# A change to a kernel

A Trainium2 kernel in raw Bass. Each change is traced through the code before it is run; then its result is given, and at the end why.

## The inputs

The reference program's inputs, by name, type and shape:

~~~text
L0_attn_x: float32 [16, 1024, 256]
L0_attn_ln_gamma: float32 [256]
L0_attn_ln_beta: float32 [256]
L0_attn_Wq: float32 [256, 256]
L0_attn_bq: float32 [256]
L0_attn_Wk: float32 [256, 256]
L0_attn_bk: float32 [256]
L0_attn_Wv: float32 [256, 256]
L0_attn_bv: float32 [256]
L0_attn_Wo: float32 [256, 256]
L0_attn_bo: float32 [256]
L0_ffn_combine_weights: float32 [2048, 8]
L0_ffn_top_idx: int32 [512, 8]
L0_ffn_W1: float32 [8, 256, 1024]
L0_ffn_b1: float32 [8, 1024]
L0_ffn_W2: float32 [8, 1024, 256]
L0_ffn_b2: float32 [8, 256]
L0_c: float32 [16, 256]
L0_wmod: float32 [256, 1536]
~~~

## The kernel

This version passes the check below. Parts that the changes do not touch are left out, as marked.

~~~python
from contextlib import ExitStack
import concourse.bass as bass
import numpy as np
from concourse import mybir
F32 = mybir.dt.float32
BF16 = mybir.dt.bfloat16
I32 = mybir.dt.int32
U32 = mybir.dt.uint32
ALU = mybir.AluOpType
ACT = mybir.ActivationFunctionType
AX = mybir.AxisListType
P = 128
HEADS = 16
NG = 4
HG = HEADS // NG
DMA = 16
EPS = 1e-5
NMOD = 7
M_SA, M_CA1, M_A2, M_GA, M_SB, M_CB1, M_GB = range(NMOD)
# ... lines 20 to 22 left out
def wait_apart(eng, sem, value):
    eng.wait_ge(sem, value)
    eng.nop(nofuse=True)
def reuse(eng, sem, value):
    if not isinstance(value, int) or value > 0:
        eng.wait_ge(sem, value)
# ... lines 29 to 33 left out
def build(nc, a, out):
    x = a["L0_attn_x"]
    B, L, D = x.shape
    DH = D // HEADS
    T = L // P
    KC = D // P
    ROWS = len(Q_TERMS) * DH
    _, E, = a["L0_ffn_combine_weights"].shape
    SEL = a["L0_ffn_combine_weights"].shape[0]
    C = a["L0_ffn_top_idx"].shape[0]
    FF = a["L0_ffn_W1"].shape[2]
    SB = SEL // L
    assert (DH, KC, ROWS) == (16, 2, 96) and L == 1024 and B % 2 == 0 and SEL == SB * L
    mods_d = nc.dram_tensor("mods", [B, NMOD, D], F32, kind="Internal").ap()
    bias_d = nc.dram_tensor("bias_parts", [3, 3 * D], BF16, kind="Internal").ap()
    out_bias_d = nc.dram_tensor("out_bias_parts", [B, 3, D], BF16, kind="Internal").ap()
    b2_d = nc.dram_tensor("b2_parts", [3, E * D], BF16, kind="Internal").ap()
    resid_d = nc.dram_tensor("resid", [B, P, T, D], F32, kind="Internal").ap()
    q_d = nc.dram_tensor("q_parts", [B, NG, 3, DH * HG, L], BF16, kind="Internal").ap()
# ... lines 53 to 58 stand in the diff
    with ExitStack() as outer:
        keep = lambda n, s, d: outer.enter_context(nc.sbuf_tensor(n, s, d))
        ident = keep("ident", [P, P], F32)
        mask = keep("mask", [P, 512], F32)
        rope = keep("rope", [P, T, 2 * DH], F32)
        w_all = keep("w_all", [P, KC, 3 * D], F32)
        wo = keep("wo", [P, KC, D], F32)
        bias3 = keep("bias3", [3, 3 * D], BF16)
        ones3 = keep("ones3", [3, P], BF16)
# ... lines 68 to 75 stand in the diff
    KC = D // P
    E = tok_d.shape[1] - D
    T = rope.shape[1]
    scale = (D // HEADS) ** -0.5
    with ExitStack() as ctx:
        sb = lambda n, s, d: ctx.enter_context(nc.sbuf_tensor(n, s, d))
        sem = lambda n: ctx.enter_context(nc.semaphore(n))
# ... lines 83 to 93 left out
        rows = sb("rows", [B, NMOD, D], F32)
        sign = sb("sign", [B, 2, D], F32)
        size = sb("size", [B, 2, D], F32)
        ob = sb("ob", [B, D], F32)
# ... lines 98 to 115 left out
        stored = sem("p0_stored")
        reload = sem("p0_reload")
        block = ctx.enter_context(nc.Block())
# ... lines 119 to 140 left out
        def _(sp):
            for dst, src in loads:
                sp.dma_start(dst, src).then_inc(loaded, DMA)
            with nc.allow_non_contiguous_dma("one column per contraction chunk"):
                for dst, src in small:
                    sp.dma_start(dst, src).then_inc(loaded, DMA)
                sp.dma_start(tok_d[:, D:D + E], a["L0_ffn_combine_weights"]).then_inc(comb, DMA)
            sp.wait_ge(rows_done, 1)
            sp.dma_start(mods_d, rows[:, :, :]).then_inc(stored, DMA)
            sp.dma_start(out_bias_d, ob3[:, :, :]).then_inc(stored, DMA)
            sp.wait_ge(rows_done, 2)
            sp.dma_start(bias_d.rearrange("(o k) n -> o k n", o=1), beff3[:, :, :]).then_inc(stored, DMA)
            sp.wait_ge(rows_done, 3)
            sp.dma_start(b2_d.rearrange("(o k) n -> o k n", o=1), b2p[:, :, :]).then_inc(stored, DMA)
            sp.wait_ge(stored, 4 * DMA)
            sp.wait_ge(comb, DMA)
            sp.dma_start(bias3[:, :], bias_d).then_inc(reload, DMA)
            sp.wait_ge(reload, DMA)
        @block.scalar
        def _(act):
            act.wait_ge(loaded, LOADED)
            nc.scalar.activation(e[:, :], c[:, :], ACT.Exp, scale=-1.0).then_inc(exp_done, 1)
        @block.tensor
        def _(pe):
            pe.wait_ge(loaded, LOADED)
            pe.wait_ge(silu_done, 1)
            for k in range(KC):
                last = pe.transpose(ps[:, 0, k * B:(k + 1) * B], silu[:, k * P:(k + 1) * P], ident[0:B, 0:B])
            last.then_inc(silu_t_done, 1)
            pe.wait_ge(silu_t_copied, 1)
            for n in range(3):
                for k in range(KC):
                    last = pe.matmul(ps[0:B, 1 + n, :], silu_t[:, k, :], wmod[:, k, n * 512:(n + 1) * 512],
                                     start=(k == 0), stop=(k == KC - 1))
            last.then_inc(mod_done, 1)
            for bank, lo, hi in ((4, 0, 2 * D), (5, 2 * D, 3 * D)):
                for k in range(KC):
                    last = pe.matmul(ps[0:1, bank, 0:hi - lo], beta[:, k:k + 1], w_raw[:, k, lo:hi],
                                     start=(k == 0), stop=(k == KC - 1))
            last.then_inc(bias_done, 1)
        @block.vector
        def _(dve):
# ... lines 183 to 192 left out
            dve.tensor_tensor(silu[:, :], c[:, :], e[:, :], ALU.mult).then_inc(silu_done, 1)
# ... lines 194 to 215 left out
            split3(dve, link, ob[:, :], ob3[:, 0, :], ob_rest[:, :], ob3[:, 1, :], ob3[:, 2, :]).then_inc(rows_done, 1)
# ... lines 217 to 224 left out
def phase1(nc, x, ps, ident, rope, w_all, bias3, ones3, mods_d, resid_d, q_d, k_d, v_d):
    B, L, D = x.shape
    T = L // P
    KC = D // P
# ... lines 229 to 231 left out
    PS_X, PS_QK, PS_V, PS_T = 0, 2, 4, 6
    with ExitStack() as ctx:
        sb = lambda n, s, d: ctx.enter_context(nc.sbuf_tensor(n, s, d))
        sem = lambda n: ctx.enter_context(nc.semaphore(n))
        pair = lambda n: (sem(n + "0"), sem(n + "1"))
# ... lines 237 to 241 left out
        res = sb("res", [P, 2, T, D], F32)
# ... lines 243 to 277 left out
        block = ctx.enter_context(nc.Block())
# ... lines 279 to 298 left out
        def _(sp):
            def load(bt):
                b, half, p = bt
                reuse(sp, r_done, b * T - T)
                reuse(sp, h_done, b * T - T)
                sp.dma_start(xin[:, p], x[b].rearrange("(t p) d -> p t d", p=P)).then_inc(x_in[p], DMA)
                sp.dma_start(mods[:, p], mods_d[b, 0:3, :].partition_broadcast(P)) \
                  .then_inc(mod_in[p], DMA)
# ... lines 307 to 310 left out
            def store(bt):
                b, half, p = bt
                sp.wait_ge(v_copied, b * T + T)
                for g in range(NG):
                    sp.dma_start(v_d[b, g], v_st[:, p, g].rearrange("p t n -> p (t n)")).then_inc(v_stored[p], DMA)
                sp.wait_ge(mid_done, b * T + T)
                sp.wait_ge(lo_done, b * T + T)
                for which, dst in enumerate((q_d, k_d)):
                    for g in range(NG):
                        for part in range(3):
                            sp.dma_start(dst[b, g, part],
                                         stage[64 * (g % 2):64 * (g % 2) + 64, p, part, 2 * which + g // 2, :]) \
                              .then_inc(stage_stored[p], DMA)
            def step(it, n, loads=True):
# ... lines 325 to 346 left out
        def _(dve):
# ... lines 348 to 379 left out
            def front_xn(bt):
                b, half, p = bt
                dve.wait_ge(sdh_done, b + 1)
                dve.reciprocal(rsh[:, p, :], sd[:, 1, :]).then_inc(rsh_done, 1)
                dve.wait_ge(rsh_done, b + 1)
                reuse(dve, xt_done, b * T - T)
                for t in range(T):
                    dve.tensor_scalar(xn[:, p, t, :], h[:, p, t, :], agh[:, p, t, 0:1], rsh[:, p, t:t + 1],
                                      ALU.subtract, ALU.mult).then_inc(xn_done, 1)
            def rotate(bt, t):
# ... lines 390 to 396 left out
                bank = ps[:, PS_QK + s, :]
                dve.tensor_tensor(view(m1[:, s, :]), view(bank), tab(0), ALU.mult)
                dve.tensor_tensor(view(m2[:, s, :]), view(bank), tab(1), ALU.mult).then_inc(rope_mul, 1)
                dve.wait_ge(rope_mul, b * T + t + 1)
                reuse(dve, qt_done, b * T + t - 1)
                src = lambda y: y[:, s, :].rearrange("p (a h i e) -> p a h i e", a=8, h=HG, e=2)
                dst = qr[:, s, :].rearrange("p (a i e h) -> p a h i e", a=8, h=HG, e=2)
# ... lines 404 to 449 left out
        def _(act):
# ... lines 451 to 469 left out
            def copy_v(bt, t):
# ... lines 471 to 474 left out
                dst = v_st[:, p, :, t, :].rearrange("p g (h n) -> p g h n", h=HG)[:, :, :, 0:D // HEADS]
                nc.scalar.copy(dst, ps[:, PS_V + t % 2, 0:D].rearrange("p (g h n) -> p g h n", g=NG, h=HG)) \
                  .then_inc(v_copied, 1)
            def high(bt, t):
# ... lines 479 to 482 left out
                nc.scalar.copy(stage[:, p, 0, :, t * P:(t + 1) * P],
                               ps[:, PS_T + t % 2, :].rearrange("p (a n) -> p a n", a=4)).then_inc(hi_done, 1)
# ... lines 485 to 524 left out
        def _(pool):
            def scaled(bt, t):
# ... lines 527 to 531 left out
                pool.tensor_tensor(h[:, p, t, :], h1[:, p, t, :], mods[:, p, M_CA1, :], ALU.mult).then_inc(h_mul, 1)
                pool.wait_ge(h_mul, b * T + t + 1)
                pool.tensor_tensor(h[:, p, t, :], h[:, p, t, :], mods[:, p, M_SA, :], ALU.add).then_inc(h_done, 1)
            def residual(bt, t):
# ... lines 536 to 538 left out
                pool.tensor_tensor(res[:, p, t, :], h1[:, p, t, :], mods[:, p, M_A2, :], ALU.mult).then_inc(r_mul, 1)
                pool.wait_ge(r_mul, b * T + t + 1)
                pool.tensor_tensor(res[:, p, t, :], res[:, p, t, :], xin[:, p, t, :], ALU.add).then_inc(r_done, 1)
# ... lines 542 to 567 left out
        def _(pe):
# ... lines 569 to 575 left out
            def project(bt, t):
                b, half, p = bt
                pe.wait_ge(xt_copied, b * T + t + 1)
                reuse(pe, rope_mul, b * T + t - 1)
                for bank, lo, hi, done in ((PS_QK + t % 2, 0, QK, qk_done), (PS_V + t % 2, QK, 3 * D, v_done)):
                    if bank >= PS_V:
                        reuse(pe, v_copied, b * T + t - 1)
                    o = ps[:, bank, 0:hi - lo]
                    pe.matmul(o, ones3[:, :], bias3[:, lo:hi], start=True, stop=False)
                    for k in range(KC):
                        ins = pe.matmul(o, x_t[:, t % 2, k, :], w_all[:, k, lo:hi], start=False, stop=(k == KC - 1))
                    ins.then_inc(done, 1)
# ... lines 588 to 594 left out
            def both(fr, bk, first=False, more=True):
                if first:
                    turn_x(bk, 0)
                for t in range(T):
                    if t + 1 < T:
                        turn_x(bk, t + 1)
                    project(bk, t)
                    if t >= 1:
                        turn_qk(bk, t - 1)
                    elif not first:
                        turn_qk(before(bk), T - 1)
# ... lines 606 to 613 stand in the diff
    HALF = L // 2
    PIECES = []
    for c in range(2):
        block = lambda j, at: (j, at, max(j * P, c * HALF), (c + 1) * HALF - max(j * P, c * HALF))
        PIECES += [(c, [block(j, 0)]) for j in range(4 * c + 1)]
        PIECES += [(c, [block(4 * c + 1, 0), block(4 * c + 3, 384)]), (c, [block(4 * c + 2, 0)])]
    diag = lambda piece: piece[1][0][0] >= 4 * piece[0]
    width = lambda piece: sum(w for _, _, _, w in piece[1])
# ... lines 622 to 639 left out
    TURN = 4
    SLOTS.insert(TURN, None)
    NS = len(SLOTS)
    NR = NS - 1
    real = lambda s: s - (s > TURN)
    FILLS = []
    for s, slot in enumerate(SLOTS):
        FILLS += [(s, 0), (s, 1)]
# ... lines 648 to 653 stand in the diff
    with ExitStack() as ctx:
        sb = lambda n, s, d: ctx.enter_context(nc.sbuf_tensor(n, s, d))
        sem = lambda n: ctx.enter_context(nc.semaphore(n))
        many = lambda n, k: [sem(f"{n}{i}") for i in range(k)]
        q = sb("q_rows", [P, UNITS, HG, L], BF16)
        k = sb("k_rows", [P, UNITS, HG, L], BF16)
        v = sb("v_rows", [P, UNITS, T, HG, 2 * DH], F32)
        prob = sb("prob", [P, RING, HG, 512], F32)
        unit_b = sb("unit_b", [P, P], BF16)
        mask_b = sb("mask_b", [P, P], BF16)
        mx = sb("mx", [P, 2, HG, T], F32)
        mx0 = sb("mx0", [P, 2, HG, 4], F32)
# ... lines 666 to 671 stand in the diff
        turned = sem("p2_turned")
        max_done = sem("p2_max_done")
        m_hi, m_left, m_mid = sem("p2_m_hi"), sem("p2_m_left"), sem("p2_m_mid")
        m_parts, m_saved = sem("p2_m_parts"), sem("p2_m_saved")
# ... lines 676 to 683 stand in the diff
            b, g, u = un
            return (b, g - 1, u - 1) if g else (b - 1, NG - 1, u - 1)
        def bank(g, n):
            return (n + g) % BANKS
        def earlier(u, g, n, per):
            return u * per + (n + 1 - BANKS if g or n else 0)
        assert NEXP % BANKS == 1
        def steps(eng, prologue, step, epilogue=lambda: None):
            prologue()
            for u in range(B * NG):
                step(unit(0, u), unit(0, u + AHEAD) if u + AHEAD < B * NG else None)
            epilogue()
        @block.sync
        def _(sp):
            def load(un):
                b, g, u = un
                row = lambda d, part, n: d[b, g, part:part + n].rearrange("s (d h) t -> (s d) h t", h=HG)
                for dst, src in (
                    (q[0:48, g], row(q_d, 0, 3)), (q[48:80, g], row(q_d, 0, 2)), (q[80:96, g], row(q_d, 0, 1)),
                    (k[0:16, g], row(k_d, 0, 1)), (k[16:32, g], row(k_d, 0, 1)), (k[32:48, g], row(k_d, 0, 1)),
                    (k[48:64, g], row(k_d, 1, 1)), (k[64:80, g], row(k_d, 1, 1)), (k[80:96, g], row(k_d, 2, 1)),
                ):
                    sp.dma_start(dst, src).then_inc(qk_in[g], DMA)
                sp.dma_start(v[:, g].rearrange("p t h n -> p (t h n)"), v_d[b, g]).then_inc(v_in[g], DMA)
            def maxima(un):
                b, g, u = un
                sp.wait_ge(m_parts, u + 1)
                sp.dma_start(max_d[g].rearrange("s r n -> r s n"), m3[:, g % 2]).then_inc(m_saved, DMA)
                sp.wait_ge(m_saved, u * DMA + DMA)
                sp.dma_start(q[ROWS:AUG, g].rearrange("s h t -> s (h t)"), max_d[g].rearrange("s r n -> s (r n)")) \
                  .then_inc(m_in[g], DMA)
            def store(un, c):
# ... lines 716 to 721 stand in the diff
                maxima(unit(0, 0))
            def step(un, ahead):
                b, g, u = un
                final = isinstance(b, int) and b == LAST
                if not (isinstance(b, int) and b == 0 and g == 0):
                    was = prior(un)
                    if not (final and g):
# ... lines 729 to 741 stand in the diff
            def select(un, i):
                b, g, u = un
                wait_apart(pool, exp_done, u * NEXP + (i + 1) * HG)
                for _, at, _, _ in PIECES[i][1]:
                    own = prob[:, (g * NPC + i) % RING, :, at:at + P]
                    pool.affine_select(out=own, in_=own, compare_op=ALU.is_ge, fill=0.0, base=0,
                                       pattern=[[0, HG], [1, P]], channel_multiplier=-1).then_inc(sel_done, 1)
            def parts(un):
                b, g, u = un
                rest = m_rest[:, g % 2, :]
                wait_apart(pool, m_left, u + 1)
# ... lines 753 to 771 stand in the diff
                b, g, u = un
                dve.wait_ge(a_free, u * NR + NR)
                late = mx[:, g % 2, :, 4:8]
                dve.tensor_tensor(late, late, mx0[:, g % 2], ALU.max).then_inc(max_done, 1)
            def negate(un):
                b, g, u = un
                hi, src = m3[:, g % 2, 0, :], ps[0:HG * T, PS_A + 2 * (TURN % 2), 0:P]
                dve.wait_ge(turned, u + 1)
                reuse(dve, m_saved, u * DMA - DMA)
                dve.tensor_scalar(hi, src, -1.0, None, ALU.mult).then_inc(m_hi, 1)
                dve.wait_ge(m_hi, u + 1)
                dve.scalar_tensor_tensor(m_rest[:, g % 2, :], src, -1.0, hi, ALU.mult, ALU.subtract).then_inc(m_left, 1)
            def largest(un, s):
                b, g, u = un
                at = PS_A + 2 * (s % 2)
# ... lines 787 to 789 left out
                if per == 4:
                    src = ps[:, at:at + 2, :].rearrange("p b (r n) -> p b r n", r=4)
                    dst = m[:, :, 0:8:4].rearrange("p h t -> p t h")
                elif per == 2:
                    src = ps[:, at:at + 2, :].rearrange("p b (r n) -> p (b r) n", r=2)
                    dst = m[:, :, i]
                else:
# ... lines 797 to 823 stand in the diff
                b, g, u = un
                act.wait_ge(pv_done, u * NPC + (FIRST_HALF if c == 0 else NPC))
                reuse(act, o_stored[c], u * DMA)
                nc.scalar.copy(o_sb[:, c, :], ps[:, PS_O, :]).then_inc(o_copied, 1)
            def exp(un, i):
                b, g, u = un
                w = width(PIECES[i])
                for h in range(HG):
                    n = i * HG + h
                    act.wait_ge(b_ready, u * NEXP + n + 1)
                    if h == 0:
                        reuse(act, pv_done, u * NPC + i - RING + 1)
                    src = ps[:, PS_B + bank(g, n), 0:w]
                    nc.scalar.activation(prob[:, (g * NPC + i) % RING, h, 0:w], src, ACT.Exp).then_inc(exp_done, 1)
            def step(un, ahead, first=False):
                for i in range(NPC):
                    if i == LAG and not first:
                        copy_out(prior(un), 1)
                    if i == LAG + FIRST_HALF:
                        copy_out(un, 0)
                    exp(un, i)
            for u in range(B * NG):
                step(unit(0, u), None, first=(u == 0))
            copy_out(unit(LAST, NG - 1), 1)
        @block.tensor
        def _(pe):
            def fill(un, n, first=False):
                b, g, u = un
                s, half = FILLS[n]
# ... lines 853 to 865 stand in the diff
                for r, (h, i, col, k0, w) in enumerate(todo):
                    ins = pe.matmul(ps[:, at, col:col + w], q[0:ROWS, g, h, i * P:(i + 1) * P],
                                    k[0:ROWS, g, h, k0:k0 + w], start=(r == 0), stop=True, skip_group_check=True)
                h, i, col, k0, w = todo[0]
                if k0 + w == (i + 1) * P:
                    per = len(todo)
                    own = ps[:, at, :].rearrange("p (r n) -> p r n", r=per)[:, :, w - P:w]
                    ins = pe.matmul(own, unit_b[:, :], mask_b[:, :].rearrange("p (o n) -> p o n", o=1)
                                    .to_broadcast([P, per, P]), start=False, stop=True, skip_group_check=True)
                if half == 1:
                    ins.then_inc(a_ready, 1)
            def turn_max(un):
                b, g, u = un
# ... lines 879 to 884 stand in the diff
                if n == 0:
                    pe.wait_ge(m_in[g], b * DMA + DMA)
                reuse(pe, exp_done, earlier(u, g, n, NEXP))
                for j, at, q0, w in PIECES[i][1]:
                    ins = pe.matmul(ps[:, PS_B + bank(g, n), at:at + w], k[0:AUG, g, h, j * P:(j + 1) * P],
                                    q[0:AUG, g, h, q0:q0 + w], start=True, stop=True)
                ins.then_inc(b_ready, 1)
            def weigh(un, i):
# ... lines 893 to 899 left out
                pe.wait_ge(exp_done, u * NEXP + (i + 1) * HG)
# ... lines 901 to 909 left out
            def prologue():
# ... lines 911 to 914 left out
                pe.wait_ge(ones_set, NG)
            def step(un, ahead, first=False):
                for i in range(NPC):
                    for h in range(HG):
                        scores_for_exp(un, i, h)
                        n = i * HG + h
                        if ahead is not None and n < len(FILLS):
                            fill(ahead, n)
# ... lines 923 to 928 stand in the diff
                        weigh(prior(un), NPC + i - LAG)
            prologue()
            for u in range(B * NG):
# ... lines 932 to 1060 stand in the diff
    E = W - D
    C = a["L0_ffn_top_idx"].shape[0]
    FF = a["L0_ffn_W1"].shape[2]
    KC, CT, FT, NT = D // P, C // P, FF // P, SEL // P
    PER_B = NT // SB
    PS_X, PS_H, PS_Y, PS_S, PS_I = 0, 2, 4, 6, 7
    YR = 8
    assert SB == 2
    with ExitStack() as ctx:
        sb = lambda n, s, d: ctx.enter_context(nc.sbuf_tensor(n, s, d))
        sem = lambda n: ctx.enter_context(nc.semaphore(n))
        pair = lambda n: (sem(n + "0"), sem(n + "1"))
        x2 = sb("x2_all", [P, NT, D], F32)
# ... lines 1074 to 1092 left out
        first = sb("first", [P, E * CT], F32)
# ... lines 1094 to 1100 left out
        gate = sb("gate4", [P, 2, D], F32)
# ... lines 1102 to 1120 left out
        block = ctx.enter_context(nc.Block())
# ... lines 1122 to 1124 left out
        def _(sp):
            sp.dma_start(x2[:, :, :], sum_d[0:SEL].rearrange("(n p) d -> p n d", p=P)).then_inc(x_in, DMA)
            for b in range(SB):
                sp.dma_start(mods[:, b], mods_d[b, M_SB:M_GB + 1, :].partition_broadcast(P)) \
                  .then_inc(loaded, DMA)
            with nc.allow_non_contiguous_dma("a few indices per row"):
                sp.dma_start(idx[:, :, :], a["L0_ffn_top_idx"].rearrange("(c p) e -> p c e", p=P)).then_inc(loaded, DMA)
                sp.dma_start(spare[:, :], a["const_iota"][0:P].rearrange("(p o) -> p o", o=1)).then_inc(loaded, DMA)
            sp.dma_start(b1r[:, :], a["L0_ffn_b1"].rearrange("e (f p) -> (e f) p", p=P)).then_inc(loaded, DMA)
            sp.dma_start(b2[:, :], b2_d).then_inc(loaded, DMA)
            def weights(e):
                if e >= 2:
                    sp.wait_ge(y_done, (e - 1) * CT)
                sp.dma_start(w1[:, e % 2], a["L0_ffn_W1"][e].rearrange("(k p) f -> p k f", p=P)).then_inc(w_in[e % 2], DMA)
                sp.dma_start(w2[:, e % 2], a["L0_ffn_W2"][e].rearrange("(f p) d -> p f d", p=P)).then_inc(w_in[e % 2], DMA)
            for e in range(2):
                weights(e)
            sp.wait_ge(spare_set, 1)
            sp.dma_start(sum_d[SEL:SEL + P], y[:, 0, :]).then_inc(spare_in, DMA)
            sp.wait_ge(h_done, NT)
            sp.dma_start(tok_d[:, 0:D].rearrange("(n p) d -> p n d", p=P), h2[:, :, :]).then_inc(h_stored, DMA)
            for e in range(2, E):
                weights(e)
            sp.wait_ge(added, DMA * E * CT)
            sp.dma_start(out[0:SB].rearrange("b (n p) d -> (b n) (p d)", p=NT),
                         sum_d[0:SEL].rearrange("(n p) d -> n (p d)", p=NT)).then_inc(moved, DMA)
            sp.wait_ge(moved, DMA)
        @block.gpsimd
        def _(pool):
# ... lines 1154 to 1160 left out
            def add(e, c):
# ... lines 1162 to 1167 left out
                pool.indirect_dma_start(
                    sum_d, bass.IndirectOffsetOnAxis(ap=dest[:, n:n + 1].bitcast(U32), axis=0),
                    ys[:, n % YR, :], None, compute_op=ALU.add).then_inc(added, DMA)
            pool.memset(y[:, 0, :], 0.0).then_inc(spare_set, 1)
            pool.wait_ge(loaded, DMA * NLOAD)
            for i, n in enumerate(range(BY_DVE, NT)):
                b = n // PER_B
                pool.wait_ge(xn_done, i + 1)
                pool.tensor_tensor(h2[:, n, :], h2[:, n, :], mods[:, b, 1, :], ALU.mult).then_inc(h_mul, 1)
                pool.wait_ge(h_mul, i + 1)
                pool.tensor_tensor(h2[:, n, :], h2[:, n, :], mods[:, b, 0, :], ALU.add).then_inc(h_done, 1)
# ... lines 1179 to 1188 left out
        def _(dve):
# ... lines 1190 to 1199 left out
            dve.reciprocal(rs[:, :], sd[:, :]).then_inc(rs_done, 1)
# ... lines 1201 to 1205 left out
            for n in range(BY_DVE):
                dve.wait_ge(xn_done, NT - BY_DVE + n + 1)
                dve.tensor_tensor(h2[:, n, :], h2[:, n, :], mods[:, n // PER_B, 1, :], ALU.mult).then_inc(v_mul, 1)
            for n in range(BY_DVE):
                dve.wait_ge(v_mul, n + 1)
                dve.tensor_tensor(h2[:, n, :], h2[:, n, :], mods[:, n // PER_B, 0, :], ALU.add).then_inc(h_done, 1)
            dve.tensor_copy(idxf[:, :].rearrange("p (e c) -> p e c", e=E), idx[:, :, :].rearrange("p c e -> p e c")) \
               .then_inc(idx_ready, 1)
            dve.tensor_scalar(later[:, :], mask[:, 384:512], 0.0, None, ALU.is_lt).then_inc(chain, 1)
# ... lines 1215 to 1217 left out
            dve.tensor_scalar(second[:, :], idxf[:, :], float(SEL // SB), None, ALU.is_ge).then_inc(chain, 1)
            dve.tensor_scalar(first[:, :], idxf[:, :], float(SEL // SB), None, ALU.is_lt).then_inc(chain, 1)
            dve.tensor_scalar(away[:, :], idxf[:, :], -1.0, spare[:, :], ALU.mult, ALU.add).then_inc(chain, 1)
            dve.wait_ge(chain, 5)
            dve.tensor_scalar(away[:, :], away[:, :], float(SEL), None, ALU.add).then_inc(chain, 1)
            def repeats(e):
# ... lines 1224 to 1231 left out
                dve.tensor_tensor(twice[:, :, :], same[:, e % 2],
                                  later[:, :].rearrange("p (o n) -> p o n", o=1).to_broadcast([P, CT, P]),
                                  ALU.mult).then_inc(twice_done, 1)
# ... lines 1235 to 1239 left out
                dve.tensor_tensor(again[:, own], again[:, own], away[:, own], ALU.mult).then_inc(dest_chain, 1)
                dve.wait_ge(dest_chain, 3 * e + 2)
                dve.tensor_tensor(again[:, own], again[:, own], idxf[:, own], ALU.add).then_inc(dest_chain, 1)
                dve.wait_ge(dest_chain, 3 * e + 3)
                dve.tensor_copy(dest[:, own], again[:, own]).then_inc(dest_done, 1)
            def gate_rows(n):
# ... lines 1246 to 1250 left out
                dve.scalar_tensor_tensor(gate[:, n % 2, :], mods[:, 0, 2, :], first[:, n:n + 1], gate1[:, n % 2, :],
                                         ALU.mult, ALU.add).then_inc(gate_done, 1)
            for e in range(E):
                for c in range(CT):
# ... lines 1255 to 1257 left out
                    dve.tensor_copy(gx_t[:, :, c * P:(c + 1) * P],
                                    ps[:, PS_X + c % 2, 0:D].rearrange("p (k n) -> p k n", k=KC)).then_inc(gt_copied, 1)
                repeats(e)
                for c in range(CT):
# ... lines 1262 to 1269 left out
                    dve.scalar_tensor_tensor(y[:, n % 2, :], ps[:, PS_Y + c % 2, 0:D], gx[:, e % 2, c, D + e:D + e + 1],
                                             gate[:, n % 2, :], ALU.mult, ALU.mult).then_inc(y_scaled, 1)
        @block.scalar
        def _(act):
            act.wait_ge(ag_done, 1)
            nc.scalar.activation(sd[:, :], ag[:, :, 1], ACT.Sqrt, bias=eps[:, :]).then_inc(sd_done, 1)
            act.wait_ge(b1_copied, 1)
            def take(n):
                act.wait_ge(s_done, n + 1)
                if n >= YR:
                    act.wait_ge(added, DMA * (n - YR + 1))
                nc.scalar.copy(ys[:, n % YR, :], ps[:, PS_S, 0:D]).then_inc(s_copied, 1)
            for e in range(E):
                for f in range(FT):
                    n = e * FT + f
                    act.wait_ge(hid_done, n + 1)
                    if f == 0 and e >= 1:
                        act.wait_ge(y_done, e * CT)
                    nc.scalar.activation(hid[:, f, :], ps[:, PS_H + f % 2, :], ACT.Gelu_apprx_tanh,
                                         bias=b1[:, n:n + 1]).then_inc(act_done, 1)
                    if f == 0 and e >= 1:
                        take(e * CT - 1)
                for c in range(CT - 1):
                    take(e * CT + c)
            take(E * CT - 1)
        @block.tensor
        def _(pe):
# ... lines 1297 to 1371 left out
def kernel(**inputs):
# ... lines 1373 to 1380 left out
    B, L, D = arrays['L0_attn_x'].shape
# ... lines 1382 to 1388 left out
~~~

## The check

Each version is built for the chip and then run in the instruction-level simulator with its race detector on. The run must end, and the outputs must be finite and agree with the reference within bounds. A version can fail by a data race, a semaphore race, a deadlock, NaN or inf, wrong values, a read of memory that it has not written, or a refusal by the build. The simulator fills memory that was never written with NaN and refuses most reads of bytes that still belong to an earlier tile. The race detector takes semaphore waits and drains, with what follows from them, as order. Queue order serves between TensorE's matmuls and transposes, except in the row-tile case below; on another engine it does not order a compute instruction's write after an earlier compute instruction's read, whatever the distance. It also counts as data races, when nothing orders them, two engines on one PSUM bank and 32-partition quadrant, reads included; two matmuls from different row tiles of one tiling mode into one bank and quadrant; and two Pool instructions in which different Q7 cores both read or both write the same 16 partitions, the cores being counted from each operand's start partition. A wait on an engine's compute instruction covers its earlier compute instructions. Most reads of SBUF or PSUM bytes last written under another tensor's name are refused, padding included.

## Change 1, to the kernel above

~~~diff
--- before.py
+++ after.py
@@ -53,6 +53,7 @@
     k_d = nc.dram_tensor("k_parts", [B, NG, 3, DH * HG, L], BF16, kind="Internal").ap()
     v_d = nc.dram_tensor("v_ones", [B, NG, P, T * HG * 2 * DH], F32, kind="Internal").ap()
     max_d = nc.dram_tensor("neg_max", [NG, 3, HG * T, P], BF16, kind="Internal").ap()
+    rec_d = nc.dram_tensor("rec_den", [2, HEADS, L], F32, kind="Internal").ap()
     att_d = nc.dram_tensor("att", [B, NG, P, L], F32, kind="Internal").ap()
     tok_d = nc.dram_tensor("tok_rows", [SEL, D + E], F32, kind="Internal").ap()
     sum_d = nc.dram_tensor("sum_rows", [SEL + P, D], F32, kind="Internal").ap()
@@ -68,8 +69,8 @@
         ps = outer.enter_context(nc.psum_tensor("ps", [P, 8, 512], F32))
         phase0(nc, a, ps, ident, mask, rope, w_all, wo, bias3, ones3, mods_d, bias_d, out_bias_d, b2_d, tok_d)
         phase1(nc, x, ps, ident, rope, w_all, bias3, ones3, mods_d, resid_d, q_d, k_d, v_d)
-        phase2(nc, B, L, ps, ident, mask, q_d, k_d, v_d, max_d, att_d)
-        phase3(nc, B, L, D, ps, ident, wo, ones3, mods_d, out_bias_d, resid_d, att_d, sum_d, out)
+        phase2(nc, B, L, D, ps, ident, mask, wo, ones3, mods_d, out_bias_d, resid_d, q_d, k_d, v_d, max_d, att_d, rec_d,
+               sum_d, out)
         phase4(nc, a, SB, ps, ident, mask, ones3, mods_d, b2_d, tok_d, sum_d, out)
 def phase0(nc, a, ps, ident, mask, rope, w_all, wo, bias3, ones3, mods_d, bias_d, out_bias_d, b2_d, tok_d):
     B, _, D = mods_d.shape
@@ -606,8 +607,11 @@
                 if fr is not None:
                     turn_x(fr, 0)
             run(pe, lambda fr: None, both, lambda bk: turn_qk(bk, T - 1))
-def phase2(nc, B, L, ps, ident, mask, q_d, k_d, v_d, max_d, att_d):
+def phase2(nc, B, L, D, ps, ident, mask, wo, ones3, mods_d, out_bias_d, resid_d, q_d, k_d, v_d, max_d, att_d, rec_d,
+           sum_d, out):
     T = L // P
+    KC = D // P
+    SB = (sum_d.shape[0] - P) // L
     DH = q_d.shape[3] // HG
     ROWS = len(Q_TERMS) * DH
     AUG = ROWS + 3
@@ -648,6 +652,8 @@
     assert NS % 2 == 0 and len(FILLS) <= NEXP
     NLD = 9
     PS_A, PS_B, PS_O = 0, 4, 7
+    PS_OUT = PS_A + 1
+    PS_TAIL = (PS_A + 1, PS_A + 3)
     BANKS = 3
     UNITS = NG
     AHEAD = 2
@@ -666,6 +672,14 @@
         m_rest = sb("m_rest", [HG * T, 2, P], F32)
         m3 = sb("m3", [HG * T, 2, 3, P], BF16)
         o_sb = sb("o_sb", [P, 2, HALF], F32)
+        num = sb("num", [P, 2, KC, L], F32)
+        rec_b = sb("rec_b", [P, KC, L], F32)
+        den = sb("den", [P, P], F32)
+        rec = sb("rec", [P, P], F32)
+        res = sb("res_b", [P, 2, T, D], F32)
+        gate = sb("gate_b", [P, 2, D], F32)
+        ob = sb("ob_b", [3, 2, D], BF16)
+        wg = sb("wg", [P, 2, KC, D], F32)
         qk_in, v_in, m_in = many("p2_qk_in", UNITS), many("p2_v_in", UNITS), many("p2_m_in", UNITS)
         ones_set, consts = sem("p2_ones_set"), sem("p2_consts")
         a_ready, a_free = sem("p2_a_ready"), sem("p2_a_free")
@@ -676,8 +690,18 @@
         b_ready, exp_done, sel_done = sem("p2_b_ready"), sem("p2_exp"), sem("p2_sel")
         pv_done, o_copied = sem("p2_pv"), sem("p2_o_copied")
         o_stored = many("p2_o_stored", 2)
+        num_in, den_in, res_in, small_in = many("p2_num_in", 2), sem("p2_den_in"), many("p2_res_in", 2), many("p2_small_in", 2)
+        rec_done, rec_saved, rec_in = sem("p2_rec"), sem("p2_rec_saved"), sem("p2_rec_in")
+        att_ready, wg_done = sem("p2_att_ready"), sem("p2_wg")
+        out_done, x2_done, x2_stored = sem("p2_out"), sem("p2_x2"), many("p2_x2_stored", 2)
         block = ctx.enter_context(nc.Block())
         LAST = B - 1
+        BEHIND = 6
+        PAIRS = T // 2
+        JOBS = B * PAIRS
+        assert PAIRS == NG and TURN % 2 == 0
+        def job_of(u):
+            return u - BEHIND if u >= BEHIND else None
         def unit(b, n):
             return b + n // NG, n % NG, b * NG + n
         def prior(un):
@@ -716,6 +740,33 @@
                 b, g, u = un
                 wait_apart(sp, o_copied, u * 2 + c + 1)
                 sp.dma_start(att_d[b, g, :, c * HALF:(c + 1) * HALF], o_sb[:, c, :]).then_inc(o_stored[c], DMA)
+            def fetch(b):
+                p, half = b % 2, b // 2
+                for c in range(2):
+                    sp.wait_ge(o_stored[c], (b + 1) * NG * DMA)
+                rows = att_d[b].rearrange("g (h n) t -> (g h) n t", h=HG)
+                reuse(sp, rec_done, b)
+                sp.dma_start(den[:, :], rows[:, DH, :].rearrange("h (x t) -> h x t", t=P)).then_inc(den_in, DMA)
+                reuse(sp, out_done, (b - 1) * PAIRS)
+                for k in range(KC):
+                    sp.dma_start(num[:, p, k, :], rows[8 * k:8 * k + 8, 0:DH, :]).then_inc(num_in[p], DMA)
+                sp.dma_start(gate[:, p], mods_d[b, M_GA, :].partition_broadcast(P)).then_inc(small_in[p], DMA)
+                sp.dma_start(ob[:, p], out_bias_d[b]).then_inc(small_in[p], DMA)
+                reuse(sp, x2_stored[p], half * DMA)
+                sp.dma_start(res[:, p], resid_d[b]).then_inc(res_in[p], DMA)
+            def save_reciprocals(b):
+                sp.wait_ge(rec_done, b + 1)
+                sp.dma_start(rec_d[b % 2].rearrange("h (x t) -> (h x) t", t=P), rec[:, :]).then_inc(rec_saved, DMA)
+            def spread_reciprocals(b):
+                sp.wait_ge(rec_saved, b * DMA + DMA)
+                reuse(sp, att_ready, b * PAIRS)
+                for k in range(KC):
+                    src = rec_d[b % 2, 8 * k:8 * k + 8, :].rearrange("h (o t) -> h o t", o=1).to_broadcast([8, DH, L])
+                    sp.dma_start(rec_b[:, k, :], src).then_inc(rec_in, DMA)
+            def store_rows(b):
+                sp.wait_ge(x2_done, (b + 1) * PAIRS)
+                dst = sum_d[b * L:(b + 1) * L] if b < SB else out[b]
+                sp.dma_start(dst.rearrange("(t p) d -> p t d", p=P), res[:, b % 2]).then_inc(x2_stored[b % 2], DMA)
             def prologue():
                 for n in range(UNITS):
                     load(unit(0, n))
@@ -729,13 +780,26 @@
                         wait_apart(sp, pv_done, was[2] * NPC + NPC)
                         load(unit(was[0], was[1] + NG))
                     store(was, 1)
+                if g == 1 and b >= 1:
+                    save_reciprocals(b - 1)
                 if not (final and g == NG - 1):
                     maxima(unit(b, g + 1))
+                if g == 0 and b >= 1:
+                    fetch(b - 1)
+                if g == 1 and b >= 1:
+                    spread_reciprocals(b - 1)
                 store(un, 0)
+                if g == 2 and b >= 2:
+                    store_rows(b - 2)
             def epilogue():
                 store(unit(LAST, NG - 1), 1)
-                for c in range(2):
-                    sp.wait_ge(o_stored[c], B * NG * DMA)
+                fetch(LAST)
+                save_reciprocals(LAST)
+                spread_reciprocals(LAST)
+                store_rows(LAST - 1)
+                store_rows(LAST)
+                for p in range(2):
+                    sp.wait_ge(x2_stored[p], DMA * (B // 2))
             steps(sp, prologue, step, epilogue)
         @block.gpsimd
         def _(pool):
@@ -753,19 +817,28 @@
                 pool.tensor_copy(m3[:, g % 2, 1, :], rest).then_inc(m_mid, 1)
                 pool.wait_ge(m_mid, u + 1)
                 pool.tensor_tensor(m3[:, g % 2, 2, :], rest, m3[:, g % 2, 1, :], ALU.subtract).then_inc(m_parts, 1)
+            def normalise(b):
+                pool.wait_ge(num_in[b % 2], (b // 2 + 1) * KC * DMA)
+                pool.wait_ge(rec_in, (b + 1) * KC * DMA)
+                for r in range(PAIRS):
+                    at = slice(r * 2 * P, (r + 1) * 2 * P)
+                    pool.tensor_tensor(num[:, b % 2, :, at], num[:, b % 2, :, at], rec_b[:, :, at], ALU.mult) \
+                        .then_inc(att_ready, 1)
             def step(un, ahead):
                 for i in range(NPC):
                     if diag(PIECES[i]):
                         select(un, i)
                     if i == 3 and ahead is not None:
                         parts(prior(ahead))
+                    if i == 6 and un[1] == 1 and un[0] >= 1:
+                        normalise(un[0] - 1)
                 if ahead is None and un[1] == NG - AHEAD:
                     parts(unit(LAST, NG - 1))
             def prologue():
                 for g in range(NG):
                     pool.memset(k[ROWS:P, g], 1.0).then_inc(ones_set, 1)
                 parts(unit(0, 0))
-            steps(pool, prologue, step)
+            steps(pool, prologue, step, lambda: normalise(LAST))
         @block.vector
         def _(dve):
             def finish(un):
@@ -797,27 +870,55 @@
                     src = ps[:, at:at + 2, 0:w]
                     dst = mx0[:, g % 2, h:h + 2, i - 4] if i >= 4 and k0 == 0 else m[:, h:h + 2, i]
                 dve.tensor_reduce(dst, src, AX.X, ALU.max).then_inc(a_free, 1)
-            def whole(un, first=False):
+            def invert(b):
+                dve.wait_ge(den_in, b * DMA + DMA)
+                reuse(dve, rec_saved, b * DMA)
+                dve.reciprocal(rec[:, :], den[:, :]).then_inc(rec_done, 1)
+            def gated(b):
+                dve.wait_ge(small_in[b % 2], (b // 2 + 1) * (2 * DMA))
+                reuse(dve, out_done, (b - 1) * PAIRS)
+                for k in range(KC):
+                    ins = dve.tensor_tensor(wg[:, b % 2, k, :], wo[:, k, :], gate[:, b % 2, :], ALU.mult)
+                ins.then_inc(wg_done, 1)
+            def add_rows(j, bank):
+                b, r = j // PAIRS, j % PAIRS
+                rows = res[:, b % 2, 2 * r:2 * r + 2, :]
+                dve.wait_ge(res_in[b % 2], (b // 2 + 1) * DMA)
+                dve.wait_ge(out_done, j + 1)
+                dve.tensor_tensor(rows, ps[:, bank, :].rearrange("p (r n) -> p r n", r=2), rows, ALU.add) \
+                   .then_inc(x2_done, 1)
+            def whole(un, now=None, first=False):
                 for s in range(NS):
-                    if s == 2 and not first:
+                    if now is not None and now[1] == 1 and now[0] >= 1 and s == 5:
+                        invert(now[0] - 1)
+                    if now is not None and now[1] == 1 and now[0] >= 1 and s == 12:
+                        gated(now[0] - 1)
+                    if un is not None and s == 2 and not first:
                         finish(prior(un))
-                    if s != TURN:
+                    if un is not None and s != TURN:
                         largest(un, s)
-                    elif not first:
+                    elif un is not None and not first:
                         negate(prior(un))
+                    if s == TURN and now is not None and job_of(now[2]) is not None:
+                        add_rows(job_of(now[2]), PS_OUT)
             def prologue():
                 for n in range(AHEAD):
                     whole(unit(0, n), first=(n == 0))
             def step(un, ahead):
-                if ahead is not None:
-                    whole(ahead)
-                elif un[1] == NG - AHEAD:
+                if ahead is None and un[1] == NG - AHEAD:
                     final = unit(LAST, NG - 1)
                     finish(final)
                     negate(final)
+                whole(ahead, now=un)
+            def epilogue():
+                for j in range(JOBS - BEHIND, JOBS):
+                    if j == LAST * PAIRS:
+                        invert(LAST)
+                        gated(LAST)
+                    add_rows(j, PS_TAIL[j % 2])
             dve.tensor_copy(unit_b[:, :], ident[:, :]).then_inc(consts, 1)
             dve.tensor_copy(mask_b[:, :], mask[:, 384:512]).then_inc(consts, 1)
-            steps(dve, prologue, step)
+            steps(dve, prologue, step, epilogue)
         @block.scalar
         def _(act):
             def copy_out(un, c):
@@ -853,13 +954,18 @@
                 at = PS_A + 2 * (s % 2) + half
                 if n == 0:
                     pe.wait_ge(qk_in[g], b * (DMA * NLD) + DMA * NLD)
+                j = job_of(u - AHEAD)
                 if s == TURN:
                     if not first and half == 0:
                         pe.wait_ge(a_free, u * NR + s - 1)
                         turn_max(prior(un))
+                    if half == 1 and j is not None:
+                        project(j, PS_OUT)
                     return
                 if half == 0 and s - 2 == TURN:
                     reuse(pe, m_left, u)
+                    if j is not None:
+                        pe.wait_ge(x2_done, j + 1)
                 elif half == 0:
                     reuse(pe, a_free, u * NR + (real(s - 2) + 1 if s >= 2 else s - 1))
                 todo = SLOTS[s][half]
@@ -879,6 +985,19 @@
                 pe.wait_ge(max_done, u + 1)
                 pe.transpose(ps[0:HG * T, PS_A + 2 * (TURN % 2), 0:P], mx[:, g % 2].rearrange("p h t -> p (h t)"),
                              ident[:, :]).then_inc(turned, 1)
+            def project(j, bank):
+                b, r = j // PAIRS, j % PAIRS
+                if r == 0:
+                    pe.wait_ge(wg_done, b + 1)
+                    pe.wait_ge(small_in[b % 2], (b // 2 + 1) * (2 * DMA))
+                pe.wait_ge(att_ready, j + 1)
+                for t in (2 * r, 2 * r + 1):
+                    o = ps[:, bank, (t % 2) * D:(t % 2) * D + D]
+                    pe.matmul(o, ones3[:, :], ob[:, b % 2, :], start=(t % 2 == 0), stop=False, skip_group_check=True)
+                    for k in range(KC):
+                        ins = pe.matmul(o, num[:, b % 2, k, t * P:(t + 1) * P], wg[:, b % 2, k, :], start=False,
+                                        stop=(k == KC - 1), skip_group_check=True)
+                ins.then_inc(out_done, 1)
             def scores_for_exp(un, i, h):
                 b, g, u = un
                 n = i * HG + h
@@ -923,6 +1042,9 @@
                         if ahead is None and un[1] == NG - AHEAD and n == 4:
                             pe.wait_ge(a_free, B * NG * NR)
                             turn_max(unit(LAST, NG - 1))
+                        if ahead is None and n == 9:
+                            pe.wait_ge(x2_done, job_of(un[2]))
+                            project(job_of(un[2]), PS_OUT)
                     if i >= LAG:
                         weigh(un, i - LAG)
                     elif not first:
@@ -932,129 +1054,9 @@
                 step(unit(0, u), unit(0, u + AHEAD) if u + AHEAD < B * NG else None, first=(u == 0))
             for i in range(NPC - LAG, NPC):
                 weigh(unit(LAST, NG - 1), i)
-def phase3(nc, B, L, D, ps, ident, wo, ones3, mods_d, out_bias_d, resid_d, att_d, sum_d, out):
-    T = L // P
-    KC = D // P
-    DH = D // HEADS
-    SB = (sum_d.shape[0] - P) // L
-    PS_A, PS_T, PS_C = 0, 2, 4
-    with ExitStack() as ctx:
-        sb = lambda n, s, d: ctx.enter_context(nc.sbuf_tensor(n, s, d))
-        sem = lambda n: ctx.enter_context(nc.semaphore(n))
-        pair = lambda n: (sem(n + "0"), sem(n + "1"))
-        att = sb("att_b", [P, 2, NG, L], F32)
-        res = sb("res_b", [P, 2, T, D], F32)
-        gate = sb("gate_b", [P, 2, D], F32)
-        ob = sb("ob_b", [3, 2, D], BF16)
-        wg = sb("wg", [P, 2, KC, D], F32)
-        rec = sb("rec", [P, 2, HEADS], F32)
-        norm = sb("norm", [P, 2, D], F32)
-        n_t = sb("n_t", [P, 2, KC, P], F32)
-        x2 = sb("x2", [P, 2, T, D], F32)
-        att_in, small_in, res_in = pair("p3_att_in"), pair("p3_small_in"), pair("p3_res_in")
-        wg_done = sem("p3_wg")
-        at_done, rec_done, norm_done = sem("p3_at"), sem("p3_rec"), sem("p3_norm")
-        nt_done, nt_copied = sem("p3_nt"), sem("p3_nt_copied")
-        c_done, x2_done = sem("p3_c"), sem("p3_x2")
-        stored = pair("p3_stored")
-        block = ctx.enter_context(nc.Block())
-        def loop(eng, work):
-            for p in range(2):
-                work(p, 0, p)
-            for it in range(1, B // 2):
-                for p in range(2):
-                    work(it * 2 + p, it, p)
-        def load(sp, b, p):
-            sp.dma_start(att[:, p], att_d[b].rearrange("g p t -> p g t")).then_inc(att_in[p], DMA)
-            sp.dma_start(res[:, p], resid_d[b]).then_inc(res_in[p], DMA)
-            sp.dma_start(gate[:, p], mods_d[b, M_GA, :].partition_broadcast(P)).then_inc(small_in[p], DMA)
-            sp.dma_start(ob[:, p], out_bias_d[b]).then_inc(small_in[p], DMA)
-        @block.sync
-        def _(sp):
-            def store(b, p, dst):
-                sp.wait_ge(x2_done, b * T + T)
-                sp.dma_start(dst.rearrange("(t p) d -> p t d", p=P), x2[:, p]).then_inc(stored[p], DMA)
-            load(sp, 0, 0)
-            load(sp, 1, 1)
-            for p in range(2):
-                store(p, p, sum_d[p * L:(p + 1) * L] if p < SB else out[p])
-                load(sp, p + 2, p)
-            for it in range(1, B // 2 - 1):
-                for p in range(2):
-                    store(it * 2 + p, p, out[it * 2 + p])
-                    load(sp, it * 2 + p + 2, p)
-            for p in range(2):
-                store(B - 2 + p, p, out[B - 2 + p])
-            for p in range(2):
-                sp.wait_ge(stored[p], DMA * (B // 2))
-        @block.vector
-        def _(dve):
-            def work(b, half, p):
-                dve.wait_ge(small_in[p], half * (2 * DMA) + 2 * DMA)
-                reuse(dve, stored[p], half * DMA)
-                for k in range(KC):
-                    ins = dve.tensor_tensor(wg[:, p, k, :], wo[:, k, :], gate[:, p, :], ALU.mult)
-                ins.then_inc(wg_done, 1)
-                dve.wait_ge(res_in[p], half * DMA + DMA)
-                for t in range(T + 2):
-                    if t < T:
-                        s = t % 2
-                        dve.wait_ge(at_done, b * T + t + 1)
-                        heads = ps[:, PS_A + s, :].rearrange("p (h n) -> p h n", h=HEADS)
-                        dve.reciprocal(rec[:, s, :].rearrange("p (h o) -> p h o", o=1), heads[:, :, DH:DH + 1]) \
-                           .then_inc(rec_done, 1)
-                        dve.wait_ge(rec_done, b * T + t + 1)
-                        reuse(dve, nt_done, b * T + t - 1)
-                        dve.tensor_tensor(norm[:, s, :].rearrange("p (h n) -> p h n", h=HEADS), heads[:, :, 0:DH],
-                                          rec[:, s, :].rearrange("p (h o) -> p h o", o=1).to_broadcast([P, HEADS, DH]),
-                                          ALU.mult).then_inc(norm_done, 1)
-                    if t >= 2:
-                        s = t % 2
-                        dve.wait_ge(c_done, b * T + t - 1)
-                        dve.tensor_tensor(x2[:, p, t - 2, :], ps[:, PS_C + s, 0:D], res[:, p, t - 2, :], ALU.add) \
-                           .then_inc(x2_done, 1)
-            loop(dve, work)
-        @block.scalar
-        def _(act):
-            def work(b, half, p):
-                for t in range(T):
-                    act.wait_ge(nt_done, b * T + t + 1)
-                    reuse(act, c_done, b * T + t - 1)
-                    nc.scalar.copy(n_t[:, t % 2], ps[:, PS_T + t % 2, 0:D].rearrange("p (k n) -> p k n", k=KC)) \
-                      .then_inc(nt_copied, 1)
-            loop(act, work)
-        @block.tensor
-        def _(pe):
-            def work(b, half, p):
-                pe.wait_ge(att_in[p], half * DMA + DMA)
-                for t in range(T + 2):
-                    s = t % 2
-                    if t < T:
-                        reuse(pe, norm_done, b * T + t - 1)
-                        for g in range(NG):
-                            ins = pe.transpose(ps[:, PS_A + s, g * P:(g + 1) * P], att[:, p, g, t * P:(t + 1) * P],
-                                               ident[:, :])
-                        ins.then_inc(at_done, 1)
-                    if 1 <= t <= T:
-                        r = t - 1
-                        pe.wait_ge(norm_done, b * T + r + 1)
-                        reuse(pe, nt_copied, b * T + r - 1)
-                        for k in range(KC):
-                            ins = pe.transpose(ps[:, PS_T + r % 2, k * P:(k + 1) * P],
-                                               norm[:, r % 2, k * P:(k + 1) * P], ident[:, :])
-                        ins.then_inc(nt_done, 1)
-                    if t >= 2:
-                        r = t - 2
-                        if r == 0:
-                            pe.wait_ge(wg_done, b + 1)
-                        pe.wait_ge(nt_copied, b * T + r + 1)
-                        reuse(pe, x2_done, b * T + r - 1)
-                        o = ps[:, PS_C + r % 2, 0:D]
-                        pe.matmul(o, ones3[:, :], ob[:, p, :], start=True, stop=False)
-                        for k in range(KC):
-                            ins = pe.matmul(o, n_t[:, r % 2, k, :], wg[:, p, k, :], start=False, stop=(k == KC - 1))
-                        ins.then_inc(c_done, 1)
-            loop(pe, work)
+            for j in range(JOBS - BEHIND, JOBS):
+                pe.wait_ge(x2_done, j - 1)
+                project(j, PS_TAIL[j % 2])
 def phase4(nc, a, SB, ps, ident, mask, ones3, mods_d, b2_d, tok_d, sum_d, out):
     SEL, W = tok_d.shape
     D = mods_d.shape[2]
~~~

### Trace

1. Diff in order.
 - `rec_d` is added in DRAM. `phase3` goes and `phase2` takes its operands.
 - `PS_OUT` is bank 1 and `PS_TAIL` is (1, 3).
 - New SBUF: `num`, `rec_b`, `den`, `rec`, `res`, `gate`, `ob`, `wg`. There are 16 new semaphores, and `BEHIND = 6`, `JOBS = B * PAIRS`.
 - Sync gains `fetch`, `save_reciprocals`, `spread_reciprocals`, `store_rows`.
 - Pool gains `normalise`. Vector gains `invert`, `gated`, `add_rows` and an epilogue.
 - TensorE gains `project` in `fill`, at `n == 9` of the last two units, and in a tail loop.

2. Numbers. L=1024, T=8, D=256, KC=2, NG=4, so PAIRS=4. PIECES has 3+7=10 entries, so NPC=10 and NEXP=40. Write N = B*4 for both units and jobs. Unit u carries job u-6. Units up to N-1 reach job N-7, and the tail takes N-6 to N-1. No job is missed or doubled.

3. Space. New bytes per partition: 16384+8192+512+512+16384+2048+1024+4096 = 49152. The outer tensors listed take 13568 and the older printed phase 2 tensors, without `prob`, take 89472. The sum is 152192. `prob` costs 8192 per ring slot and RING is not printed. Seven slots fit under about 208 KiB. No exact total can be formed.

4. Does `fetch` read `att_d` too early? At unit (b,0) it follows `store(was, 1)` and waits both `o_stored[c]` for `b*NG*DMA`. All four units of batch b-1 have landed in both halves. `num[p]` is reused from batch b-3: `reuse(sp, out_done, (b - 2) * PAIRS)` in terms of the outer b asks for 4b-8, and jobs up to 4b-7 belong to earlier units. It is both sufficient and reachable. `res[p]` waits `x2_stored[p]` at half*16, which is the store of b-3 issued at (b-1, 2). These loads close.

5. Is the reciprocal chain circular at (b,1)? Sync waits `rec_done` b, and Vector's `invert(b-1)` runs at s=5 of that step, with `den` fetched at (b,0). Vector needs only fills from TensorE, whose `m_in` for this unit came in the preceding step. Sync then does `maxima(unit(b,2))`, needing Pool's `parts` at i=3, and `spread_reciprocals`. Pool meets `normalise` only at i=6, after those parts. `rec_b` is protected by `att_ready` 4(b-1). No cycle appears.

6. Is each count enough for its data? For batch 0: `num_in[0]` wants 32 (two loads), `rec_in` 32, `small_in[0]` 32, `res_in[0]` 16. For batch 2 the parity counts double, while `rec_in` wants 96 after three batches. They match. `wg_done` increments once per batch on the second product, and the earlier product is covered by it.

7. Operands. `den` rows are h*8+x, written back through `(h x) t`, so the layout agrees. `rec_b` holds 16 copies per head, as `num` holds 16 rows per head. `normalise` is SBUF only, legal on Pool. `add_rows` has one PSUM input and writes SBUF. Both projections share a bank of 2*256 fp32 columns. Only t even has `start=True`. That clears the whole bank's bits, the second group overwrites its own columns first, and then adds. The sums are right.

8. Bank 1 in steady state. In a fill at n=8, TensorE waits `a_free` for u*NR+3, so slot 2's reader is done with banks 0 and 1. `turn_max` takes bank 0 and n=9 projects into bank 1. Vector's `negate` reads only bank 0. Slot 6 reuses the pair after `reuse(pe, m_left, u)` and `pe.wait_ge(x2_done, j + 1)`. For job 0: out_done 1, Vector adds, x2_done 1, then slot 6. Closed by that wait.

9. Last two units. At unit N-2, n=4 waits all `a_free`, then `turn_max` uses bank 0. At n=9, `pe.wait_ge(x2_done, job_of(un[2]))` is N-8, so jobs 0..N-9 are read, and job N-8 goes into bank 1. At unit N-1 the wait is N-7, so job N-8 is read, and job N-7 goes into bank 1. Both are correct.

10. Tail. The loop starts with j=N-6: `pe.wait_ge(x2_done, j - 1)` and `project(j, PS_TAIL[j % 2])`. N is a multiple of 4, so N-6 is even and the bank is `PS_A + 1`, bank 1. The wait asks for N-7, which covers Vector's reads of jobs 0..N-8. But bank 1 was last filled with job N-7 by step 9, and its `add_rows` gives completion number N-6. Nothing here covers that read. The same value N-7 was already met before job N-7 was projected, so the wait adds nothing.

11. Can another wait supply the order? `project(N-6)` has r=2, so it skips `wg_done` and `small_in`. `att_ready` N-5 comes from `normalise(LAST - 1)` at unit N-3. Its Vector ancestor is `invert` at N-3, before Vector's `add_rows(N-7)` in step N-1. After n=9 of unit N-1 TensorE's printed waits are on `exp_done`, ScalarE and Pool work, and Vector's remaining reads feed none of it. Some lines of `weigh` are left out, but its printed part waits on `exp_done`. Sync's final-unit waits reach only x2_done N-8 before its epilogue. So TensorE's write of bank 1 and Vector's read of bank 1 are unordered, on all four quadrants.

12. Does later tail work mend itself? j=N-5 goes to bank 3, whose slot reader is covered by the full `a_free` wait. j=N-4 uses bank 1 after x2_done N-5, which covers N-6. From there the two-deep rotation is right. Only the handover from `PS_OUT` to `PS_TAIL[0]` is wrong.

13. Would timing hide it? Some thirty score groups lie between the two projections, so values probably survive. The detector, however, credits between two engines only waits and drains, with what follows from them. The Trainium skill's page on PSUM also says that accesses by two engines to one bank and quadrant must be guarded by semaphore.

14. Forecast. No deadlock, missing write or count error shows elsewhere in the printed lines. The finding is a PSUM data race on bank 1 between `add_rows(N-7)` and the first tail `project(N-6)`, present on every schedule as a missing order. A data race is expected.

Verdict before the run: it fails with a data race (chance of passing: 6 in 100).

### Result

The version failed with a data race.

~~~text
PsumBankConflict: PSUM bank conflict (core 0): PE WRITE(ps) and the earlier DVE READ(ps) both use PSUM bank 1, partitions 0-31, and nothing orders them: the earlier instruction is DVE instruction #2878 and engine PE is only synchronized with DVE instructions through #2877.
Prior Instruction I-14733 : DVE TensorTensor wait:S[p2_out]>=58 out=[dt.float32@res_b_set+512:[[4096, 128], [1, 512]]] in=[dt.float32@ps_set+512:[[4096, 128], [1, 512]], dt.float32@res_b_set+512:[[4096, 128], [1, 512]]] op=AluOpType.add  update:S[p2_x2]++1
Current Instruction I-37327 :  PE Matmult wait:S[p2_att_ready]>=59 out=[dt.float32@ps_set+512:[[4096, 128], [1, 256]]] in=[dt.bfloat16@ob_b_set:[[512, 3], [1, 256]], dt.bfloat16@ones3_set:[[128, 3], [1, 128]]] start_tensor_calc=True stop_tensor_calc=False tile_size=(32, 128) tile_position=(0, 0) 
~~~

## Trying a fix

Step 10 found this. With N = 64, `p2_out` 58 marks `add_rows(57)` reading bank 1, and `p2_att_ready` 59 marks `project(58)`, the first tail write there. The wait is only for 57. Starting the tail in bank 3 makes `project(59)`'s wait for 58 cover that read.

~~~diff
--- before.py
+++ after.py
@@ -654,5 +654,5 @@
     PS_A, PS_B, PS_O = 0, 4, 7
     PS_OUT = PS_A + 1
-    PS_TAIL = (PS_A + 1, PS_A + 3)
+    PS_TAIL = (PS_A + 3, PS_A + 1)
     BANKS = 3
     UNITS = NG
~~~

Job 58 now takes bank 3, whose slot readers are covered by the full `a_free` wait at unit 62. Job 59 takes bank 1 after `x2_done` 58, so job 57 is read. Later jobs wait for the read two jobs back. Writer and reader share `PS_TAIL`, and no count or allocation changes. The remaining risk is a fault in the tail, the last stores or the numerical comparison that the early stop hid. Chance of passing: 89 in 100.

The patched version passed the check.

The pass bears out the cause, in the simulator only, as the patched version was not run on a chip. The swap cures the fault: TensorE reuses bank 1 only after Vector has read job 57. It adds no wait, keeps the two-bank rotation and gives up no part of the change. The printed lines show no other handover to mend.

## Why change 1 failed

The rule is in the check and in the Trainium skill's PSUM page, which asks for semaphores per bank and quadrant. A wait that lags two jobs covers the bank's last job only if that job is at least two jobs back. Before the change, `PS_C + r % 2` rotated throughout, so `reuse(pe, x2_done, b * T + r - 1)` covered the bank's last reader.

On a chip a collision would give an error and wrong reads. Thirty score groups lie between the two projections, so an actual overlap seems unlikely (not run).

The trace in hindsight. The forecast was right. Step 10 decided it, and step 11 ruled out `att_ready` and the other printed waits as cover.

The recount gives 16 semaphores, 49152 new bytes, and 30 groups after `n == 9`.

The result settles the doubt over the left-out lines of `weigh`, on which step 11 partly rested: they give no order against this read. Step 3 stayed open because RING is not printed; the build reached the simulator, so the space fits. Step 12's claim that only the handover is wrong matches the patched version, which changes nothing else.

To carry over. When a single-buffered PSUM bank hands over to a two-bank rotation with a wait that lags by two jobs, check the first rotated job: if it lands on the bank used last, the lagging wait does not cover that bank's reader.
